# A change to a kernel

A Trainium2 kernel in Tile for eight cores. Each change is traced through the code before it is run; then its result is given, and at the end why.

## The reference

~~~python
import numpy as np
import jax
import jax.numpy as jnp
def _softmax(x, axis=-1):
    return jax.nn.softmax(x, axis=axis)
def _gelu(x):
    return jax.nn.gelu(x, approximate=True)
def _silu(x):
    return jax.nn.silu(x)
def _sigmoid(x):
    return jax.nn.sigmoid(x)
def _layernorm(x, axis=-1, eps=1e-05):
    m = jnp.mean(x, axis=axis, keepdims=True)
    v = jnp.var(x, axis=axis, keepdims=True)
    return (x - m) / jnp.sqrt(v + eps)
def _scatter_add(tgt, idx, src, axis=0):
    return tgt.at[idx].add(src)
def _segment_sum(src, seg, n):
    return jax.ops.segment_sum(src, seg, n)
kernel_name = 'mk_seq_postln_d1_jaxref_r8_5fa99a'
def setup_float32(seed: int=0):
    np.random.seed(seed)
    _w = jnp.asarray
    def _L0_attn_setup():
        import jax, jax.numpy as jnp
        import numpy as np
        from jax import lax
        D_MODEL, D_STATE, D_CONV, EXPAND = (128, 16, 4, 2)
        D_INNER = EXPAND * D_MODEL
        B, L = (2, 256)
        key = jax.random.key(0)
        ks = jax.random.split(key, 8)
        s_in = 1.0 / np.sqrt(D_MODEL)
        s_xp = 1.0 / np.sqrt(D_INNER)
        x = jax.random.normal(ks[0], (B, L, D_MODEL), dtype=jnp.float32)
        W_in = jax.random.uniform(ks[1], (2 * D_INNER, D_MODEL), minval=-s_in, maxval=s_in)
        conv_w = jax.random.uniform(ks[2], (D_INNER, 1, D_CONV), minval=-0.5, maxval=0.5)
        conv_b = jax.random.uniform(ks[3], (D_INNER,), minval=-0.5, maxval=0.5)
        W_xproj = jax.random.uniform(ks[4], (1 + 2 * D_STATE, D_INNER), minval=-s_xp, maxval=s_xp)
        W_dt = jax.random.uniform(ks[5], (D_INNER, 1), minval=-1.0, maxval=1.0)
        b_dt = jax.random.uniform(ks[6], (D_INNER,), minval=-1.0, maxval=1.0)
        A_log = jnp.log(jnp.broadcast_to(jnp.arange(1, D_STATE + 1, dtype=jnp.float32), (D_INNER, D_STATE)))
        D = jnp.ones((D_INNER,), dtype=jnp.float32)
        W_out = jax.random.uniform(ks[7], (D_MODEL, D_INNER), minval=-s_xp, maxval=s_xp)
        return {'x': x, 'W_in': W_in, 'conv_w': conv_w, 'conv_b': conv_b, 'W_xproj': W_xproj, 'W_dt': W_dt, 'b_dt': b_dt, 'A_log': A_log, 'D': D, 'W_out': W_out}
    _L0_attn_in = _L0_attn_setup()
    def _L0_ffn_setup():
        import jax, jax.numpy as jnp
        import numpy as np
        D_MODEL = 128
        HIDDEN = 512
        N_EXPERTS = 8
        TOP_K = 2
        key = jax.random.key(0)
        k_x, k_r, k_w1, k_w2 = jax.random.split(key, 4)
        x = jax.random.normal(k_x, (2, 128, D_MODEL), dtype=jnp.float32)
        Wr = jax.random.normal(k_r, (D_MODEL, N_EXPERTS), dtype=jnp.float32) * 0.02
        W1 = jax.random.normal(k_w1, (N_EXPERTS, D_MODEL, HIDDEN), dtype=jnp.float32) * 0.02
        W2 = jax.random.normal(k_w2, (N_EXPERTS, HIDDEN, D_MODEL), dtype=jnp.float32) * 0.02
        return {'x': x, 'Wr': Wr, 'W1': W1, 'W2': W2}
    _L0_ffn_in = _L0_ffn_setup()
    _d = {'L0_attn_x': _L0_attn_in['x'], 'L0_attn_W_in': _L0_attn_in['W_in'], 'L0_attn_conv_w': _L0_attn_in['conv_w'], 'L0_attn_conv_b': _L0_attn_in['conv_b'], 'L0_attn_W_xproj': _L0_attn_in['W_xproj'], 'L0_attn_W_dt': _L0_attn_in['W_dt'], 'L0_attn_b_dt': _L0_attn_in['b_dt'], 'L0_attn_A_log': _L0_attn_in['A_log'], 'L0_attn_D': _L0_attn_in['D'], 'L0_attn_W_out': _L0_attn_in['W_out'], 'L0_ffn_Wr': _L0_ffn_in['Wr'], 'L0_ffn_W1': _L0_ffn_in['W1'], 'L0_ffn_W2': _L0_ffn_in['W2']}
    _x0 = _d['L0_attn_x']
    _d['L0_attn_x'] = jax.random.normal(jax.random.fold_in(jax.random.key(0), 1), (8, 512, 128), dtype=_x0.dtype)
    del _x0
    return _d
def reference_float32(L0_attn_x, L0_attn_W_in, L0_attn_conv_w, L0_attn_conv_b, L0_attn_W_xproj, L0_attn_W_dt, L0_attn_b_dt, L0_attn_A_log, L0_attn_D, L0_attn_W_out, L0_ffn_Wr, L0_ffn_W1, L0_ffn_W2):
    def _L0_attn_ref(x, W_in, conv_w, conv_b, W_xproj, W_dt, b_dt, A_log, D, W_out):
        import jax, jax.numpy as jnp
        import numpy as np
        from jax import lax
        D_MODEL, D_STATE, D_CONV, EXPAND = (128, 16, 4, 2)
        D_INNER = EXPAND * D_MODEL
        B, L = (2, 256)
        b, l, _ = x.shape
        d_state = A_log.shape[1]
        d_conv = conv_w.shape[-1]
        xz = x @ W_in.T
        x_in, z = jnp.split(xz, 2, axis=-1)
        lhs = jnp.pad(x_in.transpose(0, 2, 1), ((0, 0), (0, 0), (d_conv - 1, 0)))
        conv = lax.conv_general_dilated(lhs, conv_w, window_strides=(1,), padding='VALID', dimension_numbers=('NCW', 'OIW', 'NCW'), feature_group_count=conv_w.shape[0])
        x_conv = jax.nn.silu(conv.transpose(0, 2, 1) + conv_b)
        ssm_in = x_conv @ W_xproj.T
        dt_raw = ssm_in[..., :1]
        B_ssm = ssm_in[..., 1:1 + d_state]
        C_ssm = ssm_in[..., 1 + d_state:]
        delta = jax.nn.softplus(dt_raw @ W_dt.T + b_dt)
        A = -jnp.exp(A_log)
        deltaA = jnp.exp(delta[..., None] * A)
        deltaB_u = delta[..., None] * B_ssm[:, :, None, :] * x_conv[..., None]
        def step(h, inp):
            dA, dBu, c = inp
            h = dA * h + dBu
            y = jnp.einsum('bds,bs->bd', h, c)
            return (h, y)
        h0 = jnp.zeros((b, deltaA.shape[2], d_state), dtype=x.dtype)
        _, ys = lax.scan(step, h0, (deltaA.transpose(1, 0, 2, 3), deltaB_u.transpose(1, 0, 2, 3), C_ssm.transpose(1, 0, 2)))
        y = ys.transpose(1, 0, 2) + x_conv * D
        y = y * jax.nn.silu(z)
        return y @ W_out.T
    def _L0_ffn_ref(x, Wr, W1, W2):
        import jax, jax.numpy as jnp
        import numpy as np
        D_MODEL = 128
        HIDDEN = 512
        N_EXPERTS = 8
        TOP_K = 2
        B, S, D = x.shape
        flat = x.reshape(-1, D)
        logits = flat @ Wr
        top_vals, top_idx = jax.lax.top_k(logits, TOP_K)
        weights = jax.nn.softmax(top_vals, axis=-1)
        top1 = top_idx[:, 0]
        w_top1 = weights[:, 0]
        h = jax.nn.gelu(jnp.einsum('td,edh->teh', flat, W1), approximate=False)
        y = jnp.einsum('teh,ehd->ted', h, W2)
        y_sel = jnp.take_along_axis(y, top1[:, None, None], axis=1)[:, 0, :]
        out = (w_top1[:, None] * y_sel).reshape(B, S, D)
        return out
    x = L0_attn_x
    x = _layernorm(x + _L0_attn_ref(x, L0_attn_W_in, L0_attn_conv_w, L0_attn_conv_b, L0_attn_W_xproj, L0_attn_W_dt, L0_attn_b_dt, L0_attn_A_log, L0_attn_D, L0_attn_W_out), axis=-1)
    x = _layernorm(x + _L0_ffn_ref(x, L0_ffn_Wr, L0_ffn_W1, L0_ffn_W2), axis=-1)
    return x
_drawn_inputs = setup_float32
def setup_float32(seed=0):
    import zlib
    import numpy as np
    out = dict(_drawn_inputs(seed))
    spreads = {'L0_attn_D': (1.0, 0.6)}
    factors = {'L0_attn_W_xproj': 8.0, 'L0_attn_W_dt': 8.0, 'L0_attn_b_dt': 8.0, 'L0_attn_A_log': 8.0}
    for name, (base, spread) in spreads.items():
        noise = np.random.default_rng([zlib.crc32(name.encode()), seed]).standard_normal(out[name].shape)
        drawn = base * np.exp(spread * noise) if base else spread * noise
        out[name] = jnp.asarray(drawn.astype(out[name].dtype))
    for name, factor in factors.items():
        out[name] = (out[name] * factor).astype(out[name].dtype)
    return out
def setup_inputs():
    return {k: jnp.asarray(v).astype(jnp.bfloat16) for k, v in setup_float32(0).items()}
def reference(**inputs):
    out = reference_float32(**{k: v.astype(jnp.float32) for k, v in inputs.items()})
    return jax.tree.map(lambda v: v.astype(jnp.bfloat16), out)
~~~

## The kernel

This version passes the check below. Lines that stand in the diff are not repeated here, as marked.

~~~python
import concourse.bass as bass
from concourse import mybir
BF = mybir.dt.bfloat16
F32 = mybir.dt.float32
U32 = mybir.dt.uint32
Op = mybir.AluOpType
AF = mybir.ActivationFunctionType
P = 128
T = 512
NS = 16
# ... lines 11 to 17 stand in the diff
    first = [(0, 0), (1, 0)]
    for q in range(2, 8):
        first += [(q - 2, 1), (q, 0)]
    first += [(6, 1), (7, 1)]
    return first + [(q, 2) for q in range(8)] + [(q, 3) for q in range(8)]
def kernel(tc, ins, outs):
    nc = tc.nc
    V, S, G, PE, SP = nc.vector, nc.scalar, nc.gpsimd, nc.tensor, nc.sync
    x_in = ins["L0_attn_x"]
    out = outs[0]
    with tc.sbuf_pool(name="const", bufs=1) as cp, tc.sbuf_pool(name="work", bufs=2) as wp, \
            tc.tile_pool(name="dram", bufs=1, space=bass.MemoryType.DRAM) as dp, \
            tc.psum_pool(name="psd", bufs=3) as psd, tc.psum_pool(name="psy", bufs=1) as psy, \
            tc.psum_pool(name="psg", bufs=3) as psg, tc.manual_schedule():
        def gps(name="g"):
            return psg.tile([P, 512], F32, name=name, tag="g")
        def dps(name="d"):
# ... lines 35 to 58 stand in the diff
        V.memset(ones[:], 1.0)
        ident = cp.tile([P, P], BF, name="ident")
        G.affine_select(out=ident[:], in_=ones[:], compare_op=Op.is_equal, fill=0.0, base=0,
                        pattern=[[-1, P]], channel_multiplier=1)
        avg = cp.tile([P, P], BF, name="avg")
        V.memset(avg[:], 1.0 / P)
        iota8 = cp.tile([P, 8], F32, name="iota8")
        G.iota(iota8[:], pattern=[[1, 8]], base=0, channel_multiplier=0, allow_small_or_imprecise_dtypes=True)
        mhalf = cp.tile([P, 1], F32, name="mhalf")
        V.memset(mhalf[:], -0.5)
        xT = cp.tile([P, 3 + T], BF, name="xT")
        V.memset(xT[:, 0:3], 0.0)
        at = {}
        for g in range(4):
# ... lines 73 to 78 stand in the diff
        ps_x = gps("ps_xT")
# ... lines 80 to 129 stand in the diff
        for h in (1, 0):
            PE.matmul(ps_dt[:], wdt[:, h, :], xc[:, h, :], start=(h == 1), stop=(h == 0))
        bt = cp.tile([P, NT, NS], BF, name="bt")
        ps_bt = dps("ps_bt")
        for n in range(NT):
            for h in range(2):
                PE.matmul(ps_bt[:, n * NS:(n + 1) * NS], xc[:, h, n * P:(n + 1) * P], wxT[:, h, 1:17],
                          start=(h == 0), stop=(h == 1))
        V.tensor_copy(bt[:], ps_bt[:, :64].rearrange("p (n s) -> p n s", n=NT))
        ct = cp.tile([NS, T], BF, name="ct")
        ps_ct = dps("ps_ct")
        for h in range(2):
            PE.matmul(ps_ct[:NS, :], wxT[:, h, 17:33], xc[:, h, :], start=(h == 0), stop=(h == 1))
        V.tensor_copy(ct[:], ps_ct[:NS, :])
        c_d = dp.tile([NT, NS, P], BF, name="c_d")
        SP.dma_start(out=c_d[:].rearrange("n s t -> s n t"), in_=ct[:].rearrange("s (n t) -> s n t", n=NT))
        cb = []
        for n in range(NT):
            c = cp.tile([P, NS, P], BF, name=f"cb{n}")
            SP.dma_start(out=c[:], in_=c_d[n].unsqueeze(0).broadcast_to([P, NS, P]))
            cb.append(c)
        w1 = cp.tile([P, 8, 512], BF, name="w1")
        SP.dma_start(out=w1[:], in_=ins["L0_ffn_W1"].rearrange("e d h -> d e h"))
        w2 = cp.tile([P, 8, 4, P], BF, name="w2")
        SP.dma_start(out=w2[:], in_=ins["L0_ffn_W2"].rearrange("e (p c) d -> p e c d", c=4))
        delta = cp.tile([P, 2, T], F32, name="delta")
        dx = cp.tile([P, 2, T], BF, name="dx")
        dxT = cp.tile([P, NT, 2, P], BF, name="dxT")
        for h in range(2):
            S.activation(delta[:, h, :], ps_dt[:], AF.Softplus, bias=bdt[:, h:h + 1], scale=wdf[:, h:h + 1])
        diagB = cp.tile([P, NT, NS, P], BF, name="diagB")
        def diag_b(n, g):
            s0, s1 = 4 * g, 4 * g + 4
# ... lines 163 to 178 stand in the diff
            dv = delta[:, h, :].rearrange("p (n t) -> p n t", n=NT)[:, lo:hi, 1:]
            for s in range(4):
                S.activation(at[h, g][:, lo:hi, s, 1:], dv, AF.Exp, scale=nA[:, h, 4 * g + s:4 * g + s + 1])
        res = cp.tile([P, NT, P], BF, name="res")
        every = [cp.tile([P, 8, P], BF, name=f"every{n}") for n in range(NT)]
        hts = {}
        chs = [None] + [cp.tile([P, 8, 4], BF, name=f"ch{n}") for n in range(1, NT)]
        y02 = psy.tile([P, 2, 2, P], F32, name="y02", tag="y02")
        y13 = psy.tile([P, 2, 2, P], F32, name="y13", tag="y13")
        ys = [y02[:, 0], y13[:, 0], y02[:, 1], y13[:, 1]]
        dD = cp.tile([P, 2, P], BF, name="dD")
        idr = cp.tile([P, P + 8], BF, name="idr")
        woT = cp.tile([P, 2, P + 8], BF, name="woT")
        order = bank_order()
        last = {n: max(i for i, b in enumerate(order) if b[1] == n) for n in range(NT)}
        bg = {}
        def at_step(k, f, *a):
            bg.setdefault(k, []).append((f, a))
        def epi_weights():
            V.tensor_copy(idr[:, :P], ident[:])
            ps = gps("ps_wo")
            wov = wo[:].rearrange("m (d h) -> m h d", h=2)
            PE.matmul(ps[:, 272:280], avg[:], wr[:], start=True, stop=True)
            V.tensor_tensor(idr[:, P:], wr[:], ps[:, 272:280], Op.subtract)
            for h in range(2):
# ... lines 204 to 256 stand in the diff
            for q in range(2):
                px = gps("px")
# ... lines 259 to 269 stand in the diff
            d = st8[n]
            if e == 0:
                d["py"] = gps("py")
# ... lines 273 to 289 stand in the diff
        def a_firsts():
            for h in range(2):
                G.tensor_tensor(a0[:].rearrange("p n (g h) s -> p n h g s", h=2)[:, :, h],
                                delta[:, h, :].rearrange("p (n t) -> p n t", n=NT)[:, :, 0:1].unsqueeze(3).broadcast_to([P, NT, 4, 4]),
                                nA[:, h, :].rearrange("p (g s) -> p g s", g=4).unsqueeze(1).broadcast_to([P, NT, 4, 4]), Op.mult)
            S.activation(a0[:], a0[:], AF.Exp)
# ... lines 296 to 325 stand in the diff
        dbs = {}
        hcs = {}
# ... lines 328 to 333 stand in the diff
            q, n = order[p]
            h, g = q % 2, q // 2
            if g == 0:
                PE.matmul(ys[n][:, h, :], dD[:, h, :], xc[:, h, n * P:(n + 1) * P],
                          start=(h == 0), stop=False)
            for s in range(4):
# ... lines 340 to 379 stand in the diff
~~~

## The check

Each version is built for the chip and then run in the instruction-level simulator with its race detector on. The run must end, and the outputs must be finite and agree with the reference within bounds. A version can fail by a data race, a semaphore race, a deadlock, NaN or inf, wrong values, a read of memory that it has not written, or a refusal by the build. The simulator fills memory that was never written with NaN and refuses most reads of bytes that still belong to an earlier tile. Tile gives a tile its slot at its first write; tiles of one tag take their slots in the order in which the code first writes them, while other ready work may be reordered; a deadlock over slots is found when the kernel is built.

## Change 1, to the kernel above

~~~diff
--- before.py
+++ after.py
@@ -11,7 +11,7 @@
 NT = 4
 EPS = 1e-5
 LAG = 3
-WARM = 20
+WARM = 27
 def input_shard_spec():
     return {"L0_attn_x": (("core_a", "core_b", "hbm"), None, None)}
 def bank_order():
@@ -35,24 +35,24 @@
             return psd.tile([P, 512], F32, name=name, tag="db")
         x_tok = cp.tile([P, NT, P], BF, name="x_tok")
         SP.dma_start(out=x_tok[:], in_=x_in[0].rearrange("(p n) m -> p n m", n=NT))
+        alog = cp.tile([P, 2, NS], BF, name="alog")
+        S.dma_start(out=alog[:], in_=ins["L0_attn_A_log"].rearrange("(p h) s -> p h s", h=2))
+        cw = cp.tile([P, 2, 4], BF, name="cw")
+        SP.dma_start(out=cw[:], in_=ins["L0_attn_conv_w"].rearrange("(p h) o k -> p h (o k)", h=2))
         w_in = cp.tile([P, 2, 2, P], BF, name="w_in")
         S.dma_start(out=w_in[:], in_=ins["L0_attn_W_in"].rearrange("(z p h) m -> p z h m", z=2, h=2))
-        cw = cp.tile([P, 2, 4], BF, name="cw")
-        SP.dma_start(out=cw[:], in_=ins["L0_attn_conv_w"].rearrange("(p h) o k -> p h (o k)", h=2))
         wx = cp.tile([33, 2 * P], BF, name="wx")
-        S.dma_start(out=wx[:], in_=ins["L0_attn_W_xproj"][:, :])
-        alog = cp.tile([P, 2, NS], BF, name="alog")
-        SP.dma_start(out=alog[:], in_=ins["L0_attn_A_log"].rearrange("(p h) s -> p h s", h=2))
+        SP.dma_start(out=wx[:], in_=ins["L0_attn_W_xproj"][:, :])
         cbias = cp.tile([P, 2], BF, name="cbias")
         SP.dma_start(out=cbias[:], in_=ins["L0_attn_conv_b"].rearrange("(p h) -> p h", h=2))
         wdp = cp.tile([P, 2], BF, name="wdp")
         SP.dma_start(out=wdp[:], in_=ins["L0_attn_W_dt"].rearrange("(p h) o -> p (h o)", h=2))
         bdt = cp.tile([P, 2], BF, name="bdt")
         SP.dma_start(out=bdt[:], in_=ins["L0_attn_b_dt"].rearrange("(p h) -> p h", h=2))
+        wo = cp.tile([P, 2 * P], BF, name="wo")
+        SP.dma_start(out=wo[:], in_=ins["L0_attn_W_out"][:, :])
         dpar = cp.tile([P, 2], BF, name="dpar")
         SP.dma_start(out=dpar[:], in_=ins["L0_attn_D"].rearrange("(p h) -> p h", h=2))
-        wo = cp.tile([P, 2 * P], BF, name="wo")
-        SP.dma_start(out=wo[:], in_=ins["L0_attn_W_out"][:, :])
         wr = cp.tile([P, 8], BF, name="wr")
         SP.dma_start(out=wr[:], in_=ins["L0_ffn_Wr"][:, :])
         ones = cp.tile([P, P], BF, name="ones")
@@ -73,6 +73,10 @@
             for h in range(2):
                 at[h, g] = cp.tile([P, NT, 4, P], F32, name=f"a{h}{g}")
                 V.memset(at[h, g][:].rearrange("p n s t -> p (n s) t")[:, :, 0:1], 0.0)
+        nA = cp.tile([P, 2, NS], F32, name="nA")
+        S.activation(nA[:], alog[:], AF.Exp)
+        tiny = cp.tile([P, 1], F32, name="tiny")
+        S.activation(tiny[:], mhalf[:], AF.Silu)
         warm = dps("warm")
         for _ in range(WARM):
             PE.matmul(warm[:, :P], ones[:], ones[:], start=True, stop=True)
@@ -80,50 +84,45 @@
         for n in range(NT):
             PE.matmul(ps_x[:].rearrange("p (t n) -> p n t", n=NT)[:, n, :], x_tok[:, n, :], ident[:],
                       start=True, stop=True)
-        V.tensor_copy(xT[:, 3:259], ps_x[:, :256])
-        S.copy(xT[:, 259:], ps_x[:, 256:])
-        dk = cp.tile([P, 2, 4, P], BF, name="dk")
-        G.affine_select(out=dk[:, 1], in_=cw[:, 1, :].unsqueeze(2).broadcast_to([P, 4, P]),
-                        compare_op=Op.is_equal, fill=0.0, base=0, pattern=[[0, 4], [-1, P]], channel_multiplier=1)
-        V.tensor_tensor(dk[:, 0], ident[:].unsqueeze(1).broadcast_to([P, 4, P]),
-                        cw[:, 0, :].unsqueeze(2).broadcast_to([P, 4, P]), Op.mult)
+        V.tensor_copy(xT[:, 3:], ps_x[:])
         wz = cp.tile([P, 2, P], BF, name="wz")
         ps_w = gps("ps_wz")
         for h in range(2):
             PE.matmul(ps_w[:, h * P:(h + 1) * P], w_in[:, 1, h, :], ident[:], start=True, stop=True)
         S.copy(wz[:], ps_w[:, :256].rearrange("p (h d) -> p h d", h=2))
+        dk = cp.tile([P, 2, 4, P], BF, name="dk")
         wc = cp.tile([P, 2, 4, P], BF, name="wc")
         pw = [gps("ps_wc0"), dps("ps_wc1")]
         for h in (1, 0):
+            G.affine_select(out=dk[:, h], in_=cw[:, h, :].unsqueeze(2).broadcast_to([P, 4, P]),
+                            compare_op=Op.is_equal, fill=0.0, base=0, pattern=[[0, 4], [-1, P]], channel_multiplier=1)
             for k in range(4):
                 PE.matmul(pw[h][:, k * P:(k + 1) * P], w_in[:, 0, h, :], dk[:, h, k, :], start=True, stop=True)
         S.copy(wc[:, 1], pw[1][:].rearrange("p (k d) -> p k d", k=4))
+        V.tensor_scalar(nA[:], nA[:], -1.0, None, Op.mult)
+        wxT = cp.tile([P, 2, 33], BF, name="wxT")
+        wdt = cp.tile([P, 2, P], BF, name="wdt")
+        ps_wx = dps("ps_wx")
+        wxv = wx[:].rearrange("j (d h) -> j h d", h=2)
+        for h in range(2):
+            PE.matmul(ps_wx[:, h * 33:(h + 1) * 33], wxv[:, h, :], ident[:33, :33], start=True, stop=True)
+            PE.matmul(ps_wx[:, 128 + h * P:128 + (h + 1) * P], wxv[0:1, h, :], ones[0:1, :], start=True, stop=True)
         V.tensor_copy(wc[:, 0], pw[0][:].rearrange("p (k d) -> p k d", k=4))
-        nA = cp.tile([P, 2, NS], F32, name="nA")
-        S.activation(nA[:], alog[:], AF.Exp)
+        V.tensor_copy(wdt[:], ps_wx[:, 128:384].rearrange("p (h d) -> p h d", h=2))
+        V.tensor_copy(wxT[:], ps_wx[:, :66].rearrange("p (h d) -> p h d", h=2))
+        wdf = cp.tile([P, 2], F32, name="wdf")
+        V.tensor_copy(wdf[:], wdp[:])
         xc = cp.tile([P, 2, T], BF, name="xc")
         sz = cp.tile([P, 2, T], BF, name="sz")
-        pz = [dps("ps_z0"), dps("ps_z1")]
+        pz = [gps("ps_z0"), gps("ps_z1")]
         for h in range(2):
             PE.matmul(pz[h][:], wz[:, h, :], xT[:, 3:], start=True, stop=True)
-        pc = [gps("ps_cv0"), gps("ps_cv1")]
+        pc = [gps("ps_cv0"), dps("ps_cv1")]
         for h in (1, 0):
             for k in range(4):
                 PE.matmul(pc[h][:], wc[:, h, k, :], xT[:, k:k + T], start=(k == 0), stop=(k == 3))
-        wxT = cp.tile([P, 2, 33], BF, name="wxT")
-        wdt = cp.tile([P, 2, P], BF, name="wdt")
-        ps_wx = gps("ps_wx")
-        wxv = wx[:].rearrange("j (d h) -> j h d", h=2)
-        for h in range(2):
-            PE.matmul(ps_wx[:, h * 33:(h + 1) * 33], wxv[:, h, :], ident[:33, :33], start=True, stop=True)
-            PE.matmul(ps_wx[:, 128 + h * P:128 + (h + 1) * P], wxv[0:1, h, :], ones[0:1, :], start=True, stop=True)
-        V.tensor_copy(wxT[:], ps_wx[:, :66].rearrange("p (h d) -> p h d", h=2))
-        V.tensor_copy(wdt[:], ps_wx[:, 128:384].rearrange("p (h d) -> p h d", h=2))
-        wdf = cp.tile([P, 2], F32, name="wdf")
-        V.tensor_copy(wdf[:], wdp[:])
-        V.tensor_scalar(nA[:], nA[:], -1.0, None, Op.mult)
-        for h in range(2):
-            S.activation(sz[:, h, :], pz[h][:], AF.Silu)
+        S.activation(sz[:, 0, :], pz[0][:], AF.Silu)
+        S.activation(sz[:, 1, :], pz[1][:], AF.Silu)
         for h in (1, 0):
             S.activation(xc[:, h, :], pc[h][:], AF.Silu, bias=cbias[:, h:h + 1])
         ps_dt = gps("ps_dt")
@@ -163,16 +162,15 @@
             G.affine_select(out=diagB[:, n, s0:s1], in_=bt[:, n, s0:s1].unsqueeze(2).broadcast_to([P, 4, P]),
                             compare_op=Op.is_equal, fill=0.0, base=0,
                             pattern=[[0, 4], [-1, P]], channel_multiplier=1)
-        for g in range(2):
-            diag_b(0, g)
-            diag_b(1, g)
-        for n in range(NT):
+        dxps = {}
+        def dx_a(n):
             t0 = n * P
             V.tensor_tensor(dx[:, :, t0:t0 + P], delta[:, :, t0:t0 + P], xc[:, :, t0:t0 + P], Op.mult)
-            ps = (gps if n % 2 else dps)("ps_dxT")
+            ps = dxps[n] = gps("ps_dxT")
             for h in range(2):
                 PE.matmul(ps[:, h * P:(h + 1) * P], dx[:, h, t0:t0 + P], ident[:], start=True, stop=True)
-            V.tensor_copy(dxT[:, n], ps[:, :256].rearrange("p (h d) -> p h d", h=2))
+        def dx_b(n):
+            V.tensor_copy(dxT[:, n], dxps[n][:, :256].rearrange("p (h d) -> p h d", h=2))
         a0 = cp.tile([P, NT, 8, 4], F32, name="a0")
         def exps(q, lo, hi):
             h, g = q % 2, q // 2
@@ -204,53 +202,57 @@
                 PE.matmul(ps[:, h * 136:h * 136 + P], wov[:, h, :], ident[:], start=True, stop=True)
                 PE.matmul(ps[:, h * 136 + P:(h + 1) * 136], wov[:, h, :], idr[:, P:], start=True, stop=True)
             V.tensor_copy(woT[:], ps[:, :272].rearrange("p (h d) -> p h d", h=2))
-        def rstd(src):
-            st = wp.tile([P, 6], F32, name="st", tag="st")
-            V.bn_stats(st[:], src)
-            mv = wp.tile([P, 2], F32, name="mv", tag="mv", bufs=4)
-            V.bn_aggr(mv[:], st[:])
-            ve = wp.tile([P, 1], F32, name="ve", tag="ve")
+        st8 = [dict() for _ in range(NT)]
+        def small(d, key, cols=1, dt=F32):
+            t = d[key] = wp.tile([P, cols], dt, name=key, tag=key, bufs=2 if cols > 8 else 3)
+            return t
+        def var_rs(d, k, st):
+            mv = small(d, "mv" + k, 2)
+            V.bn_aggr(mv[:], st)
+            ve = small(d, "ve" + k)
             V.tensor_scalar(ve[:], mv[:, 1:2], EPS, None, Op.add)
-            rs = wp.tile([P, 1], F32, name="rs", tag="rs", bufs=4)
+            rs = small(d, "rs" + k)
             G.tensor_tensor(rs[:], ve[:], mhalf[:], Op.pow)
-            return mv, rs
-        st8 = [dict() for _ in range(NT)]
-        def e_gate(n):
+        def neg_bias(d, k):
+            nb = small(d, "nb" + k)
+            V.tensor_scalar(nb[:], d["mv" + k][:, 0:1], d["rs" + k][:], -1.0, Op.mult, Op.mult)
+        def e_gate(n, copy=True):
             d = st8[n]
             t0 = n * P
             yg = wp.tile([P, 2, P], BF, name="yg", tag="yg")
+            r1 = gps("r1")
+            PE.matmul(r1[:, :136], xT[:, 3 + t0:3 + t0 + P], idr[:], start=True, stop=False)
             V.tensor_tensor(yg[:], ys[n], sz[:, :, t0:t0 + P], Op.mult)
-            r1 = d["r1"] = gps("r1")
-            PE.matmul(r1[:, :136], xT[:, 3 + t0:3 + t0 + P], idr[:], start=True, stop=False)
             for h in range(2):
                 PE.matmul(r1[:, :136], yg[:, h, :], woT[:, h, :], start=False, stop=(h == 1))
-        def e_stats(n):
-            d = st8[n]
-            r1 = d["r1"]
-            lg = wp.tile([P, 8], F32, name="lg", tag="lg")
-            V.tensor_copy(lg[:], r1[:, P:136])
-            d["ln"] = rstd(r1[:, :P])
-            m8 = d["m8"] = wp.tile([P, 8], F32, name="m8", tag="m8")
-            V.max(m8[:], lg[:])
-            i8 = wp.tile([P, 8], U32, name="i8", tag="i8")
-            V.max_index(i8[:], m8[:], lg[:])
-            i0 = wp.tile([P, 1], F32, name="i0", tag="i0")
-            V.tensor_copy(i0[:], i8[:, 0:1])
-            oh = wp.tile([P, 8], BF, name="oh", tag="oh")
-            V.tensor_scalar(oh[:], iota8[:], i0[:], None, Op.is_equal)
+            d["rt"] = r1
+            if copy:
+                rt = small(d, "rt", 136)
+                S.copy(rt[:], r1[:, :136])
+        def e_s1(n):
+            d = st8[n]
+            st = small(d, "st", 6)
+            V.bn_stats(st[:], d["rt"][:, :P])
+            V.max(small(d, "m8", 8)[:], d["rt"][:, P:136])
+        def e_s2(n):
+            d = st8[n]
+            V.max_index(small(d, "i8", 8, U32)[:], d["m8"][:], d["rt"][:, P:136])
+            var_rs(d, "a", d["st"][:])
+        def e_s3(n):
+            d = st8[n]
+            V.tensor_copy(small(d, "i0")[:], d["i8"][:, 0:1])
+            V.tensor_scalar(small(d, "oh", 8, BF)[:], iota8[:], d["i0"][:], None, Op.is_equal)
             dm = d["dm"] = wp.tile([P, 8, P], BF, name="dm", tag="dm")
-            G.affine_select(out=dm[:], in_=oh[:].unsqueeze(2).broadcast_to([P, 8, P]),
+            G.affine_select(out=dm[:], in_=d["oh"][:].unsqueeze(2).broadcast_to([P, 8, P]),
                             compare_op=Op.is_equal, fill=0.0, base=0,
                             pattern=[[0, 8], [-1, P]], channel_multiplier=1)
         def e_norm(n):
             d = st8[n]
-            mv, rs = d["ln"]
+            neg_bias(d, "a")
             x1 = d["x1"] = wp.tile([P, P], BF, name="x1", tag="x1", bufs=3)
-            V.tensor_scalar(x1[:], d["r1"][:, :P], mv[:, 0:1], rs[:], Op.subtract, Op.mult)
-            df = wp.tile([P, 1], F32, name="df", tag="df")
-            V.tensor_scalar(df[:], d["m8"][:, 0:1], d["m8"][:, 1:2], rs[:], Op.subtract, Op.mult)
-            th = d["th"] = wp.tile([P, 1], F32, name="th", tag="th", bufs=3)
-            S.activation(th[:], df[:], AF.Tanh, scale=0.5)
+            S.activation(x1[:], d["rt"][:, :P], AF.Identity, bias=d["nba"][:], scale=d["rsa"][:])
+            V.tensor_scalar(small(d, "df")[:], d["m8"][:, 0:1], d["m8"][:, 1:2], d["rsa"][:], Op.subtract, Op.mult)
+            S.activation(small(d, "th")[:], d["df"][:], AF.Tanh, scale=0.5)
         def e_disp(n):
             d = st8[n]
             xm = d["xm"] = wp.tile([P, 8, P], BF, name="xm", tag="xm")
@@ -259,11 +261,14 @@
                 PE.matmul(px[:], d["x1"][:], d["dm"][:, 4 * q:4 * q + 4, :], start=True, stop=True)
                 S.copy(xm[:, 4 * q:4 * q + 4, :], px[:].rearrange("p (e t) -> p e t", e=4))
             d["ha"] = wp.tile([P, 32, P], BF, name="ha", tag="ha")
-        def e_up(n, e):
-            d = st8[n]
-            ph = gps("ph")
+        def e_up(n, e, ph=None, rhs=None):
+            d = st8[n]
+            if ph is None:
+                ph = gps("ph")
+            if rhs is None:
+                rhs = d["xm"][:, e, :]
             for c in range(4):
-                PE.matmul(ph[:, c * P:(c + 1) * P], w1[:, e].rearrange("p (j c) -> p c j", c=4)[:, c], d["xm"][:, e, :],
+                PE.matmul(ph[:, c * P:(c + 1) * P], w1[:, e].rearrange("p (j c) -> p c j", c=4)[:, c], rhs,
                           start=True, stop=True)
             S.activation(d["ha"][:, 4 * e:4 * e + 4, :], ph[:].rearrange("p (k t) -> p k t", k=4), AF.Gelu)
         def e_down(n, e):
@@ -273,17 +278,24 @@
             for c in range(4):
                 PE.matmul(d["py"][:, :P], d["ha"][:, 4 * e + c, :], w2[:, e, c, :],
                           start=(e == 0 and c == 0), stop=(e == 7 and c == 3))
+        def e_wt(n):
+            d = st8[n]
+            V.tensor_scalar(small(d, "wt")[:], d["th"][:], 0.5, 0.5, Op.mult, Op.add)
+        def e_r2(n):
+            d = st8[n]
+            r2 = d["r2"] = wp.tile([P, P], F32, name="r2", tag="r2")
+            V.scalar_tensor_tensor(r2[:], d["py"][:, :P], d["wt"][:], d["x1"][:], Op.mult, Op.add)
+        def e_r2s(n):
+            d = st8[n]
+            V.bn_stats(small(d, "sr", 6)[:], d["r2"][:])
+        def e_r2v(n):
+            d = st8[n]
+            var_rs(d, "b", d["sr"][:])
         def e_res(n):
             d = st8[n]
-            wt = wp.tile([P, 1], F32, name="wt", tag="wt")
-            V.tensor_scalar(wt[:], d["th"][:], 0.5, 0.5, Op.mult, Op.add)
-            r2 = d["r2"] = wp.tile([P, P], F32, name="r2", tag="r2")
-            V.scalar_tensor_tensor(r2[:], d["py"][:, :P], wt[:], d["x1"][:], Op.mult, Op.add)
-            d["ln2"] = rstd(r2[:])
+            neg_bias(d, "b")
+            S.activation(res[:, n, :], d["r2"][:], AF.Identity, bias=d["nbb"][:], scale=d["rsb"][:])
         def e_out(n):
-            d = st8[n]
-            mv, rs = d["ln2"]
-            V.tensor_scalar(res[:, n, :], d["r2"][:], mv[:, 0:1], rs[:], Op.subtract, Op.mult)
             cc.remote_dma_broadcast_einops(every[n][:], res[:, n], remote_sem=cc.sems[n], repeat="R p f -> S p R f")
             cc.wait_inc(cc.sems[n], 16, acquire=[every[n][:]])
             SP.dma_start(out=out[:, n * P:(n + 1) * P, :].rearrange("r p f -> p r f"), in_=every[n][:])
@@ -296,30 +308,43 @@
         def carry_batch(n, lo, hi):
             G.tensor_tensor(chs[n][:, lo:hi].unsqueeze(3), hts[n - 1][:, lo:hi, :, P - 1:P],
                             a0[:, n, lo:hi].unsqueeze(3), Op.mult)
-        exps(0, 0, 1)
-        at_step(0, exps, 0, 1, NT)
-        at_step(0, a_firsts)
         for q in range(1, 8):
             at_step(max(0, 2 * q - 3), exps, q, 0, NT)
         for i, (n, g) in enumerate([(0, 2), (1, 2), (0, 3), (1, 3)]):
             at_step(i, diag_b, n, g)
         for g in range(4):
             at_step(8 + 2 * g, diag_b, 2, g)
-            at_step(16 + 2 * g, diag_b, 3, g)
-        at_step(3, epi_weights)
-        epi = {n: last[n] + LAG + 1 for n in range(NT)}
-        mm0 = {0: 21, 1: 25, 2: 30, 3: 39}
-        for n in range(NT):
-            k = epi[n]
-            at_step(k, e_gate, n)
-            at_step(k + 1, e_stats, n)
-            at_step(k + 2, e_norm, n)
-            at_step(max(k + 3, mm0[n] - 1), e_disp, n)
-            for e in range(8):
-                at_step(mm0[n] + e // 2, e_up, n, e)
-                at_step(mm0[n] + e // 2 + 1, e_down, n, e)
-            at_step(mm0[n] + 6, e_res, n)
-            at_step(mm0[n] + 7, e_out, n)
+            at_step(14 + 2 * g, diag_b, 3, g)
+        for n in (2, 3):
+            at_step(n, dx_a, n)
+            at_step(n + 2, dx_b, n)
+        plan = {0: dict(gate=17, s1=18, s2=19, s3=19, norm=20, disp=21, up=21),
+                1: dict(gate=19, s1=20, s2=21, s3=21, norm=22, disp=24, up=25),
+                2: dict(gate=27, s1=28, s2=28, s3=28, norm=29, disp=30, up=30)}
+        for n, pl in plan.items():
+            at_step(pl["gate"], e_gate, n)
+            at_step(pl["s1"], e_s1, n)
+            at_step(pl["s2"], e_s2, n)
+            at_step(pl["s3"], e_s3, n)
+            at_step(pl["norm"], e_norm, n)
+            at_step(pl["disp"], e_disp, n)
+            u = pl["up"]
+            if n < 2:
+                at_step(u, e_wt, n)
+                for e in range(8):
+                    at_step(u + e // 2, e_up, n, e)
+                    at_step(u + e // 2 + 1, e_down, n, e)
+                at_step(u + 6, e_r2, n)
+                at_step(u + 6, e_r2s, n)
+                at_step(u + 7, e_r2v, n)
+                at_step(u + 8, e_res, n)
+                at_step(u + 9, e_out, n)
+            else:
+                at_step(u, e_wt, n)
+                for e in range(2):
+                    at_step(u, e_up, n, e)
+                    at_step(u + 1, e_up, n, e + 2)
+                    at_step(u + 1, e_down, n, e)
         for n in (2, 3):
             at_step(last[n - 1] - 3, carry_batch, n, 0, 4)
             at_step(last[n - 1] + 1, carry_batch, n, 4, 8)
@@ -328,6 +353,8 @@
         def db_main(p):
             q, n = order[p]
             db = dbs[p] = psd.tile([P, 4, P], F32, name="db", tag="db")
+            if 3 <= p < 18:
+                PE.matmul(db[:, 0:2], ident[:], diagB[:, 0, 0:2, :], start=True, stop=True)
             PE.matmul(db[:], dxT[:, n, q % 2, :], diagB[:, n, 4 * (q // 2):4 * (q // 2) + 4, :],
                       start=True, stop=(n == 0))
         def sigma(p):
@@ -340,40 +367,113 @@
                 PE.matmul(ys[n][:, h, :], ident[:], hcs[p][:, s, :], start=False, stop=(q == 7 and s == 3))
         def hcmul(p, eng):
             q, n = order[p]
-            hc = hcs[p] = wp.tile([P, 4, P], BF, name="hc", tag="hc", bufs=7)
+            hc = hcs[p] = wp.tile([P, 4, P], BF, name="hc", tag="hc", bufs=6)
             eng.tensor_tensor(hc[:], hts[n][:, q], cb[n][:, 4 * (q // 2):4 * (q // 2) + 4, :], Op.mult)
-        on_v = {p for p in range(32) if p % 4 == 2} | {31}
+        def scan(p):
+            q, n = order[p]
+            h, g = q % 2, q // 2
+            if n not in hts:
+                hts[n] = wp.tile([P, 8, 4, P], BF, name=f"ht{n}", tag="ht", bufs=3)
+            V.tensor_tensor_scan(hts[n][:, q].rearrange("p s t -> p (s t)"),
+                                 at[h, g][:, n].rearrange("p s t -> p (s t)"),
+                                 dbs[p][:].rearrange("p s t -> p (s t)"), 0.0, Op.mult, Op.add)
+        def carry(p):
+            q, n = order[p]
+            if n == 1:
+                V.tensor_tensor(chs[1][:, q].unsqueeze(2), hts[0][:, q, :, P - 1:P],
+                                a0[:, 1, q].unsqueeze(2), Op.mult)
+            if n:
+                PE.matmul(dbs[p][:, :, 0:1], ident[:], chs[n][:, q].unsqueeze(2), start=False, stop=True)
+        on_v = {p for p in range(30) if p % 4 == 2} | {30, 31}
+        diag_b(0, 0)
+        dx_a(0)
+        diag_b(1, 0)
+        dx_b(0)
+        exps(0, 0, 1)
+        dx_a(1)
+        exps(0, 1, NT)
+        diag_b(0, 1)
+        diag_b(1, 1)
+        dx_b(1)
+        a_firsts()
+        for h in range(2):
+            V.tensor_scalar(dD[:, h, :], ident[:], dpar[:, h:h + 1], None, Op.mult)
         with tc.collective(replica_groups=[list(range(8))], shared_outs=[e[:] for e in every], sems=NT) as cc:
-            for h in range(2):
-                V.tensor_scalar(dD[:, h, :], ident[:], dpar[:, h:h + 1], None, Op.mult)
-            for p in range(3):
-                db_main(p)
-            n_steps = 32 + LAG + 30
-            for p in range(n_steps):
-                if 0 <= p - LAG < 32:
+            db_main(0)
+            db_main(1)
+            epi_weights()
+            for p in range(32):
+                if p + 1 < 32:
+                    carry(p + 1)
+                if p + 2 < 32:
+                    db_main(p + 2)
+                if p >= LAG:
                     sigma(p - LAG)
                 for f, a in bg.get(p, ()):
                     f(*a)
-                if p + 1 < 32:
-                    q1, n1 = order[p + 1]
-                    if n1:
-                        if n1 == 1:
-                            V.tensor_tensor(chs[1][:, q1].unsqueeze(2), hts[0][:, q1, :, P - 1:P],
-                                            a0[:, 1, q1].unsqueeze(2), Op.mult)
-                        PE.matmul(dbs[p + 1][:, :, 0:1], ident[:], chs[n1][:, q1].unsqueeze(2), start=False, stop=True)
-                if p < 32:
-                    q, n = order[p]
-                    h, g = q % 2, q // 2
-                    if n not in hts:
-                        hts[n] = wp.tile([P, 8, 4, P], BF, name=f"ht{n}", tag="ht", bufs=3)
-                    V.tensor_tensor_scan(hts[n][:, q].rearrange("p s t -> p (s t)"),
-                                         at[h, g][:, n].rearrange("p s t -> p (s t)"),
-                                         dbs[p][:].rearrange("p s t -> p (s t)"), 0.0, Op.mult, Op.add)
-                    if p not in on_v:
-                        hcmul(p, G)
-                if p - 1 in on_v and p < 32:
+                scan(p)
+                if p not in on_v:
+                    hcmul(p, G)
+                if p - 1 in on_v:
                     hcmul(p - 1, V)
-                if p == 31:
-                    hcmul(31, V)
-                if p + 3 < 32:
-                    db_main(p + 3)
+            hcmul(31, V)
+            d = st8[3]
+            d2 = st8[2]
+            sigma(29)
+            e_r2v(1)
+            e_up(2, 4)
+            e_down(2, 2)
+            sigma(30)
+            e_up(2, 5)
+            e_down(2, 3)
+            sigma(31)
+            e_gate(3, copy=False)
+            e_res(1)
+            e_out(1)
+            e_up(2, 6)
+            e_down(2, 4)
+            e_up(2, 7)
+            e_down(2, 5)
+            e_s1(3)
+            e_s2(3)
+            V.tensor_copy(small(d, "i0")[:], d["i8"][:, 0:1])
+            V.tensor_scalar(small(d, "ohf", 8, F32)[:], iota8[:], d["i0"][:], None, Op.is_equal)
+            x1 = d["x1"] = wp.tile([P, P], BF, name="x1", tag="x1", bufs=3)
+            V.tensor_scalar(x1[:], d["rt"][:, :P], d["mva"][:, 0:1], d["rsa"][:], Op.subtract, Op.mult)
+            pt = dps("pt")
+            PE.matmul(pt[:, :P], x1[:], ident[:], start=True, stop=True)
+            x1T = wp.tile([P, P], BF, name="x1T", tag="x1T", bufs=1)
+            V.tensor_copy(x1T[:], pt[:, :P])
+            V.tensor_scalar(small(d, "df")[:], d["m8"][:, 0:1], d["m8"][:, 1:2], d["rsa"][:], Op.subtract, Op.mult)
+            S.activation(small(d, "th")[:], d["df"][:], AF.Tanh, scale=0.5)
+            d["ha"] = wp.tile([P, 32, P], BF, name="ha", tag="ha")
+            e_up(3, 0, dps("ph"), x1T[:])
+            e_up(3, 1, dps("ph"), x1T[:])
+            e_down(2, 6)
+            e_down(2, 7)
+            e_up(3, 2, dps("ph"), x1T[:])
+            e_r2(2)
+            e_r2s(2)
+            e_r2v(2)
+            e_wt(3)
+            V.tensor_scalar(small(d, "ow", 8)[:], d["ohf"][:], d["wt"][:], None, Op.mult)
+            V.tensor_scalar(res[:, 2, :], d2["r2"][:], d2["mvb"][:, 0:1], d2["rsb"][:], Op.subtract, Op.mult)
+            e_out(2)
+            acc = x1
+            pe = None
+            for e in range(8):
+                if e + 3 < 8:
+                    e_up(3, e + 3, dps("ph"), x1T[:])
+                if e % 4 == 0:
+                    pe = gps("pe")
+                for c in range(4):
+                    PE.matmul(pe[:, (e % 4) * P:(e % 4 + 1) * P], d["ha"][:, 4 * e + c, :], w2[:, e, c, :],
+                              start=(c == 0), stop=(c == 3))
+                nacc = wp.tile([P, P], F32, name="acc", tag="acc")
+                V.scalar_tensor_tensor(nacc[:], pe[:, (e % 4) * P:(e % 4 + 1) * P], d["ow"][:, e:e + 1], acc[:],
+                                       Op.mult, Op.add)
+                acc = nacc
+            V.bn_stats(small(d, "sr", 6)[:], acc[:])
+            var_rs(d, "b", d["sr"][:])
+            V.tensor_scalar(res[:, 3, :], acc[:], d["mvb"][:, 0:1], d["rsb"][:], Op.subtract, Op.mult)
+            e_out(3)
~~~

### Trace

1. Hunks in order.
- `WARM` goes from 20 to 27. Weight DMAs are reordered, and `wx` moves to SP.
- `nA` Exp is hoisted and an unread `tiny` tile is added. `xT` becomes one copy, and both halves of `dk` go to G. `ps_wx` moves to tag "db", `ps_z0/1` to "g", `ps_cv1` to "db".
- The dx loop splits into `dx_a`/`dx_b`, holding a "g" tile between them.
- The epilogue is split into small stages on `small()` tags (2 or 3 buffers) with a new `rt` copy.
- A new `plan` places the stages. `db_main` gains an extra matmul for 3 <= p < 18. `hc` goes from 7 to 6 buffers.
- `scan`/`carry` become helpers. The loop shrinks to 32 steps, followed by an unrolled tail with a different path for block 3.

2. Setup order. `tiny` reads `mhalf`, memset above it; `nA` reads `alog`, whose DMA is issued above. `V.tensor_scalar(nA[:], nA[:], -1.0...)` precedes its users `a_firsts` and `exps`. `wdt`, `wxT` and `wdf` are all written before `ps_dt`, `ps_bt` and the Softplus. `G.affine_select(out=dk[:, h]...)` reads SBUF only, so the rule that GpSimd cannot touch PSUM holds.

3. Setup slots. First writes in "g": ps_xT, ps_wz, ps_wc0, ps_z0 (after the `xT` copy), ps_z1 (after the `wz` copy), ps_cv0 (after the `wc[:, 0]` copy), ps_dt (after `sz` 0). In "db": warm, ps_wc1, ps_wx, ps_cv1, ps_bt, ps_ct. Every releasing reader is written above the write that needs its slot, so no cycle forms. PSUM is 3+2+3 = 8 banks; `y02` and `y13` are 2048 bytes each.

4. Order by hand. `bank_order` gives p=0 (0,0), 1 (1,0), 2 (0,1), 3 (2,0), 4 (1,1), ..., 13 (7,0), 14 (6,1), 15 (7,1), then n=2 at 16–23 and n=3 at 24–31. Thus `last` = 13, 15, 23, 31.

5. Is `carry(p + 1)`, now ahead of `scan(p)`, reading an unscanned state? carry(2) at step 1 needs scan(0); carry(4) at step 3 needs scan(1); carry(15) at step 14 needs scan(13). For n=2, `carry_batch` runs at steps 12 and 16; q=3 and q=7 of n=1 are scanned at p=8 and p=15; carry(16) is at step 15 and carry(20) at step 19. For n=3 the batches are at 20 and 24, with uses from 23 and from 27. Each write comes first.

6. Inputs of `db_main`. Before the loop come diag_b(0,0), (1,0), (0,1), (1,1), and `dx_b` 0 and 1. p=7 needs diag (0,2), written at step 0, used at step 5. p=16+2g is issued at step 14+2g, after diag at 8+2g; p=24+2g at step 22+2g, after 14+2g. dxT 2 and 3 are written at steps 4 and 5, first used at steps 14 and 22. `exps` q=1 lands at step 0 for scan(1), q=7 at step 11 for scan(13).

7. Does the extra `PE.matmul(db[:, 0:2], ident[:], diagB[:, 0, 0:2, :], start=True, stop=True)` leave a residue? The next matmul covers the whole `db` with `start=True`. The Trainium skill's PSUM page says such a write clears the bank's bits and overwrites, and that TensorE writes land in issue order. The carry afterwards accumulates on column 0 with `start=False`. Closed by that overwrite.

8. "db" slots: at step p, db p, p+1 and p+2 are live, and scan(p-1) is already written. Three slots suffice. `hc`: written at step p or p+1, read by `sigma` at p+3; fewer than six are live. In the tail, hcmul(30) is at step 31, hcmul(31) follows the loop, and sigma 29, 30, 31 come after.

9. Shared Y banks. `sigma(16)` at step 19 starts a group in `y02`; sigma(13) closed block 0 at step 16, and its gate read is at step 17. For `y13`, sigma(15) is at 18, gate 1 at 19, and sigma(24) at 27. Gate 2 at 27 follows sigma(23) at 26. A `start` clears bits, not data, and the earlier group in its bank is closed by then, so no partial sum is lost.

10. "g" slots in the epilogue. py0 lives from step 22 to `e_r2(0)` at 27, py1 from 26 to 31. At 26, py0, py1 and one `ph` make three. At 27 the list has `e_r2(0)` before block 1's work and gate 2. At 31 `e_r2(1)` precedes `e_down(2, 0)`, which opens py2. In the tail, py2, block 3's `r1` and one `ph` make three; `pe` comes after `e_r2(2)`. `dx_a` 2 and 3 hold two at most.

11. Are stages lost beyond step 31? Block 1 has `e_r2v` at 32, `e_res` at 33, `e_out` at 34, none executed by `range(32)`. The tail calls `e_r2v(1)`, `e_res(1)`, `e_out(1)`. Block 2 has ups 0–3 and downs 0–1 in the loop; the tail supplies ups 4–7 and downs 2–7. Nothing is lost.

12. Work tags. `ha`: ha2 opens at 30 after ha0's last read at 25; ha3 opens after ha1's at 29. xm2 at 30 follows xm0 (24). x1 of block 3 needs x1_0, last read at 27. dm, rt, r2 and the three-buffer smalls release likewise. hts[3] at step 24 follows hts[0]'s last reader near step 14.

13. Block 3. `pt` is x1 transposed, copied to `x1T`; each expert multiplies it unmasked, and `ow` = one-hot times weight selects on accumulation. That equals masking, because unselected experts are multiplied by zero. Four groups share a `pe` bank, each finished before the next `start`; V reads are kept off PE writes by bank-level dependencies. `scalar_tensor_tensor` has one PSUM tensor input. `V.max` and `V.max_index` read `rt` from PSUM with `m8` in SBUF, within the one-PSUM-input rule.

14. Norms: `nb` = -mean*rs, and Identity with scale `rs` gives (x-mean)*rs. The keys `mva`, `rsa`, `nba`, `mvb`, `rsb`, `nbb` match between writer and reader.

15. SBUF bytes per partition, padded to 32. Const pool: `at` 65536, `cb` 16384, `diagB` 16384, w1+w2 16384, `every` 8192, delta 4096, dk+wc 4096, dx+dxT 4096, xc+sz 4096, remaining small tiles 10816: 150080. Work: ht 24576, ha 16384, hc 6144, dm 4096, xm 4096, yg 1024, r2 1024, x1 768, rt 1088, acc 1024, x1T 256, 19 small tags of 96 = 1824: 62304. Total 212384 against about 212,800 (about 208 KiB). It fits by about 400 bytes; a seventh `hc` would not, which is what the cut to 6 pays for. Hidden reservations by the builder are the residual risk.

16. Semaphores: each `e_out(n)` uses its own `cc.sems[n]`, called once, in order 0, 1, 2, 3, identically on every core.

17. Forecast: no fault found. The riskiest new access is the tight "g" rotation around steps 26–31, closed by `e_r2` standing ahead of the next allocation; the next is the SBUF margin of about 400 bytes. The version is expected to pass.

Verdict before the run: it passes the check (chance of passing: 82 in 100).

### Result

The version passed the check.

## Why change 1 passed

A near version gave wrong values:

~~~text
AssertionError: relative error 5.000152e-01 > 2e-2
assert 0.5000152160117459 < 0.02
~~~

From that version to this one:

~~~diff
--- before.py
+++ after.py
@@ -205,5 +205,5 @@
         st8 = [dict() for _ in range(NT)]
         def small(d, key, cols=1, dt=F32):
-            t = d[key] = wp.tile([P, cols], dt, name=key, tag=key, bufs=3)
+            t = d[key] = wp.tile([P, cols], dt, name=key, tag=key, bufs=2 if cols > 8 else 3)
             return t
         def var_rs(d, k, st):
@@ -421,4 +421,5 @@
             d2 = st8[2]
             sigma(29)
+            e_r2v(1)
             e_up(2, 4)
             e_down(2, 2)
@@ -428,4 +429,6 @@
             sigma(31)
             e_gate(3, copy=False)
+            e_res(1)
+            e_out(1)
             e_up(2, 6)
             e_down(2, 4)
@@ -435,5 +438,5 @@
             e_s2(3)
             V.tensor_copy(small(d, "i0")[:], d["i8"][:, 0:1])
-            V.tensor_scalar(small(d, "oh", 8, F32)[:], iota8[:], d["i0"][:], None, Op.is_equal)
+            V.tensor_scalar(small(d, "ohf", 8, F32)[:], iota8[:], d["i0"][:], None, Op.is_equal)
             x1 = d["x1"] = wp.tile([P, P], BF, name="x1", tag="x1", bufs=3)
             V.tensor_scalar(x1[:], d["rt"][:, :P], d["mva"][:, 0:1], d["rsa"][:], Op.subtract, Op.mult)
@@ -454,5 +457,5 @@
             e_r2v(2)
             e_wt(3)
-            V.tensor_scalar(small(d, "ow", 8)[:], d["oh"][:], d["wt"][:], None, Op.mult)
+            V.tensor_scalar(small(d, "ow", 8)[:], d["ohf"][:], d["wt"][:], None, Op.mult)
             V.tensor_scalar(res[:, 2, :], d2["r2"][:], d2["mvb"][:, 0:1], d2["rsb"][:], Op.subtract, Op.mult)
             e_out(2)
~~~

The change most easily breaks where the loop was cut. The old `n_steps = 32 + LAG + 30` gave 65 steps; `for p in range(32)` runs none after step 31, so `bg.get(p, ())` is never called for a later key and the entries there are silently left unrun. This rule comes from the code.

Block 1 has `up=25`, so `e_r2v` lands at `u + 7` = 32, `e_res` at 33 and `e_out` at 34. The tail's `e_r2v(1)`, `e_res(1)` and `e_out(1)` run them by hand. Block 0's last stage is at 21 + 9 = 30; blocks 2 and 3 finish in the tail.

The near version lacks exactly those three calls. The broadcast of block 1 and its DMA to `out[:, n * P:(n + 1) * P, :]` are then never issued, so 128 of 512 tokens are not written. Every layer-normed row has nearly the same norm, so a missing quarter left at zero gives sqrt(1/4) = 0.5, against the printed 5.000152e-01. The zero fill is likely; the message names no block.

It ended in wrong values rather than a hang because announced counts are awaited at the kernel's end, and the omitted `e_out(1)` announced none.

The `ohf` rename and the two-buffer rule for `rt` explain no missing quarter; neither was run alone.

The trace in hindsight. Step 11 decided it: it counted block 1's stages at 32, 33 and 34 and found the tail calls that run them, the same three calls whose absence broke the near version. The recount agrees: 25 + 7, 25 + 8, 25 + 9.

Step 17 ranked the "g" rotation and the SBUF margin as the riskiest places; the near version shows the stage cutoff was the one that broke.

The pass settles step 15's open doubt about builder reservations: 150080 + 62304 = 212384 bytes recounts, and the build accepted the kernel. It also settles that the slot orders in steps 3, 8 and 10 build without deadlock. It says nothing about a run on the chip.

To carry over. When a change shortens a step loop that pulls work from a dictionary keyed by step, compute the last key of every block and check that each stage beyond the loop's end is called by hand.
